# Moving the round trip of the softmax row maxima through DRAM from the sync engine's queue to the ScalarE queue

A Trainium2 kernel in raw Bass, reviewed for correctness before it was run.

## The reference

~~~python
import numpy as np
import jax
import jax.numpy as jnp
def _softmax(x, axis=-1):
    return jax.nn.softmax(x, axis=axis)
def _gelu(x):
    return jax.nn.gelu(x, approximate=True)
def _silu(x):
    return jax.nn.silu(x)
def _sigmoid(x):
    return jax.nn.sigmoid(x)
def _layernorm(x, axis=-1, eps=1e-05):
    m = jnp.mean(x, axis=axis, keepdims=True)
    v = jnp.var(x, axis=axis, keepdims=True)
    return (x - m) / jnp.sqrt(v + eps)
def _scatter_add(tgt, idx, src, axis=0):
    return tgt.at[idx].add(src)
def _segment_sum(src, seg, n):
    return jax.ops.segment_sum(src, seg, n)
kernel_name = 'mk_adaln_d1_jaxref_r8_a4953c'
def setup_inputs(seed: int=0):
    np.random.seed(seed)
    _w = jnp.asarray
    def _L0_attn_setup():
        import jax, jax.numpy as jnp
        import numpy as np
        import math
        DIM_EMBD = 128
        N_HEADS = 16
        DIM_HEAD = DIM_EMBD // N_HEADS
        LAMBDA_INIT = 0.8
        EPS = 1e-05
        key = jax.random.key(seed)
        ks = jax.random.split(key, 9)
        B, N = (2, 256)
        d2 = 2 * DIM_HEAD * N_HEADS
        xavier = lambda k, shp: jax.random.uniform(k, shp, jnp.float32, -1.0, 1.0) * math.sqrt(6.0 / (shp[0] + shp[1]))
        return {'X': jax.random.normal(ks[0], (B, N, DIM_EMBD), jnp.float32), 'W_q': xavier(ks[1], (d2, DIM_EMBD)), 'W_k': xavier(ks[2], (d2, DIM_EMBD)), 'W_v': xavier(ks[3], (d2, DIM_EMBD)), 'W_o': xavier(ks[4], (DIM_EMBD, d2)), 'lambda_q1': jax.random.normal(ks[5], (N_HEADS, DIM_HEAD), jnp.float32), 'lambda_k1': jax.random.normal(ks[6], (N_HEADS, DIM_HEAD), jnp.float32), 'lambda_q2': jax.random.normal(ks[7], (N_HEADS, DIM_HEAD), jnp.float32), 'lambda_k2': jax.random.normal(ks[8], (N_HEADS, DIM_HEAD), jnp.float32), 'rms_scale': jnp.ones((2 * DIM_HEAD,), jnp.float32)}
    _L0_attn_in = _L0_attn_setup()
    def _L0_ffn_setup():
        import jax, jax.numpy as jnp
        import numpy as np
        TOP_K = 2
        NUM_EXPERTS = 8
        B, T, H, F = (4, 256, 128, 512)
        key = jax.random.key(seed)
        ks = jax.random.split(key, 6)
        s_in = 1.0 / np.sqrt(H)
        s_ff = 1.0 / np.sqrt(F)
        return {'x': jax.random.normal(ks[0], (B, T, H), dtype=jnp.float32), 'router_w': jax.random.normal(ks[1], (NUM_EXPERTS, H), dtype=jnp.float32) * s_in, 'router_b': jax.random.normal(ks[2], (NUM_EXPERTS,), dtype=jnp.float32) * 0.01, 'gate_w': jax.random.normal(ks[3], (NUM_EXPERTS, F, H), dtype=jnp.float32) * s_in, 'up_w': jax.random.normal(ks[4], (NUM_EXPERTS, F, H), dtype=jnp.float32) * s_in, 'down_w': jax.random.normal(ks[5], (NUM_EXPERTS, H, F), dtype=jnp.float32) * s_ff}
    _L0_ffn_in = _L0_ffn_setup()
    _L0_c = _w((lambda *s: np.random.randn(*s).astype(np.float32) * 0.05)(32, 128))
    _L0_wmod = _w((lambda *s: np.random.randn(*s).astype(np.float32) * 0.05)(128, 6 * 128) * 128 ** (-0.5))
    _d = {'L0_attn_X': _L0_attn_in['X'], 'L0_attn_W_q': _L0_attn_in['W_q'], 'L0_attn_W_k': _L0_attn_in['W_k'], 'L0_attn_W_v': _L0_attn_in['W_v'], 'L0_attn_W_o': _L0_attn_in['W_o'], 'L0_attn_lambda_q1': _L0_attn_in['lambda_q1'], 'L0_attn_lambda_k1': _L0_attn_in['lambda_k1'], 'L0_attn_lambda_q2': _L0_attn_in['lambda_q2'], 'L0_attn_lambda_k2': _L0_attn_in['lambda_k2'], 'L0_attn_rms_scale': _L0_attn_in['rms_scale'], 'L0_ffn_router_w': _L0_ffn_in['router_w'], 'L0_ffn_router_b': _L0_ffn_in['router_b'], 'L0_ffn_gate_w': _L0_ffn_in['gate_w'], 'L0_ffn_up_w': _L0_ffn_in['up_w'], 'L0_ffn_down_w': _L0_ffn_in['down_w'], 'L0_c': _L0_c, 'L0_wmod': _L0_wmod}
    _x0 = _d['L0_attn_X']
    _d['L0_attn_X'] = jax.random.normal(jax.random.fold_in(jax.random.key(seed), 1), (32, 256, 128), dtype=_x0.dtype)
    del _x0
    return _d
def reference(L0_attn_X, L0_attn_W_q, L0_attn_W_k, L0_attn_W_v, L0_attn_W_o, L0_attn_lambda_q1, L0_attn_lambda_k1, L0_attn_lambda_q2, L0_attn_lambda_k2, L0_attn_rms_scale, L0_ffn_router_w, L0_ffn_router_b, L0_ffn_gate_w, L0_ffn_up_w, L0_ffn_down_w, L0_c, L0_wmod):
    def _L0_attn_ref(X, W_q, W_k, W_v, W_o, lambda_q1, lambda_k1, lambda_q2, lambda_k2, rms_scale):
        import jax, jax.numpy as jnp
        import numpy as np
        import math
        DIM_EMBD = 128
        N_HEADS = 16
        DIM_HEAD = DIM_EMBD // N_HEADS
        LAMBDA_INIT = 0.8
        EPS = 1e-05
        B, N, _ = X.shape
        H, dh = (N_HEADS, DIM_HEAD)
        def split_heads(Y):
            return Y.reshape(B, N, H, 2 * dh).transpose(0, 2, 1, 3)
        Q = split_heads(X @ W_q.T)
        K = split_heads(X @ W_k.T)
        V = split_heads(X @ W_v.T)
        Q1, Q2 = (Q[..., :dh], Q[..., dh:])
        K1, K2 = (K[..., :dh], K[..., dh:])
        lam = jnp.exp(jnp.sum(lambda_q1 * lambda_k1, -1)) - jnp.exp(jnp.sum(lambda_q2 * lambda_k2, -1)) + LAMBDA_INIT
        lam = lam[None, :, None, None]
        scaling = 1.0 / math.sqrt(dh)
        causal = jnp.tril(jnp.ones((N, N), jnp.bool_))
        neg_inf = jnp.float32(-jnp.inf)
        A1 = jnp.einsum('bhqd,bhkd->bhqk', Q1, K1) * scaling
        A2 = jnp.einsum('bhqd,bhkd->bhqk', Q2, K2) * scaling
        A1 = jnp.where(causal, A1, neg_inf)
        A2 = jnp.where(causal, A2, neg_inf)
        attn = jax.nn.softmax(A1, -1) - lam * jax.nn.softmax(A2, -1)
        O = jnp.einsum('bhqk,bhkd->bhqd', attn, V)
        rms = jnp.sqrt(jnp.mean(O * O, -1, keepdims=True) + EPS)
        O = O / rms * rms_scale * (1.0 - LAMBDA_INIT)
        O = O.transpose(0, 2, 1, 3).reshape(B, N, H * 2 * dh)
        return O @ W_o.T
    def _L0_ffn_ref(x, router_w, router_b, gate_w, up_w, down_w):
        import jax, jax.numpy as jnp
        import numpy as np
        TOP_K = 2
        NUM_EXPERTS = 8
        B, T, H, F = (4, 256, 128, 512)
        logits = jnp.einsum('bth,eh->bte', x, router_w) + router_b
        topv, topi = jax.lax.top_k(logits, TOP_K)
        gates = jax.nn.softmax(topv, axis=-1)
        def body(acc, inputs):
            e, gw, uw, dw = inputs
            w = jnp.sum(gates * (topi == e), axis=-1)
            h = jax.nn.silu(jnp.einsum('bth,fh->btf', x, gw)) * jnp.einsum('bth,fh->btf', x, uw)
            y = jnp.einsum('btf,hf->bth', h, dw)
            return (acc + y * w[..., None], None)
        init = jnp.zeros_like(x)
        xs = (jnp.arange(NUM_EXPERTS), gate_w, up_w, down_w)
        out, _ = jax.lax.scan(body, init, xs)
        return out
    x = L0_attn_X
    mod = (_silu(L0_c) @ L0_wmod).reshape(L0_c.shape[0], 6, 1, -1)
    sa, ca, ga, sb, cb, gb = (mod[:, 0], mod[:, 1], mod[:, 2], mod[:, 3], mod[:, 4], mod[:, 5])
    ga = (2 * (ga >= 0) - 1) * jnp.maximum(jnp.abs(ga), 0.25)
    gb = (2 * (gb >= 0) - 1) * jnp.maximum(jnp.abs(gb), 0.25)
    h = _layernorm(x, axis=-1) * (1 + ca) + sa
    x = x + ga * _L0_attn_ref(h, L0_attn_W_q, L0_attn_W_k, L0_attn_W_v, L0_attn_W_o, L0_attn_lambda_q1, L0_attn_lambda_k1, L0_attn_lambda_q2, L0_attn_lambda_k2, L0_attn_rms_scale)
    h = _layernorm(x, axis=-1) * (1 + cb) + sb
    x = x + gb * _L0_ffn_ref(h, L0_ffn_router_w, L0_ffn_router_b, L0_ffn_gate_w, L0_ffn_up_w, L0_ffn_down_w)
    return x
_drawn_inputs = setup_inputs
def setup_inputs(seed=0):
    import zlib
    import numpy as np
    out = dict(_drawn_inputs(seed))
    spreads = {'L0_attn_rms_scale': (1.0, 0.6)}
    factors = {'L0_ffn_router_b': 22.641}
    for name, (base, spread) in spreads.items():
        noise = np.random.default_rng([zlib.crc32(name.encode()), seed]).standard_normal(out[name].shape)
        drawn = base * np.exp(spread * noise) if base else spread * noise
        out[name] = jnp.asarray(drawn.astype(out[name].dtype))
    for name, factor in factors.items():
        out[name] = (out[name] * factor).astype(out[name].dtype)
    return out
~~~

## The kernel before

This version passed the check below.

Parts that the change does not touch are left out, as marked.

~~~python
import concourse.bass as bass
from concourse import mybir
from contextlib import ExitStack
import numpy as np
F32 = mybir.dt.float32
BF16 = mybir.dt.bfloat16
I32 = mybir.dt.int32
U32 = mybir.dt.uint32
ALU = mybir.AluOpType
ACT = mybir.ActivationFunctionType
AX = mybir.AxisListType
P = 128
NB, SEQ, DIM = 32, 256, 128
NH, DH = 16, 8
NT = SEQ // P
NE, FF = 8, 512
FCH = FF // P
TILES = NB * NT
HU = NH // 2
EPS = 1e-5
LAMBDA_INIT = 0.8
SCALE = DH ** -0.5
NEG = -1e30
SLOTS = 6
HALF_ROWS = SLOTS * DH
QK_ROWS = 2 * HALF_ROWS
MAX_ROWS = 2 * 3
ALL_ROWS = QK_ROWS + MAX_ROWS
Q_SLOTS = (0, 0, 0, 1, 1, 2)
K_RUNS = ((0, 3), (3, 2), (5, 1))
VW = 32
ROUTED = 2 * NB * SEQ
REGION = NB * SEQ + P
RING = 8
GROUP, FIN_RING = 2, 4
FFN_TILES = -(-(ROUTED // P + NE - 1) // RING) * RING
LAST_PADS = FFN_TILES - ROUTED // P + 1
SORTED_ROWS = NE * REGION + LAST_PADS * P
RW = DIM + 2
SKIPPED = 1 << 20
BANK = 512
PAIRS = NH // 2
NBANKS = 3 * PAIRS
SETUP_SILU, SETUP_LAM, SETUP_ROWS, SETUP_DONE = 3, 5, 16, 18
ROUTE_DIFF, ROUTE_BOTH, ROUTE_CARRY, ROUTE_ROWS, ROUTE_STEPS = 6, 9, 12, 16, 17
NEWTON = 13
# ... lines 47 to 70 left out
def adaln_block(nc, x, w_qk, w_v, w_o, lambdas, rms_col, router_w, router_b, gate_w, up_w, down_w,
                c_t, w_mod, max_ones, ident, mask_q, before, iota, ramp, pair_no, tile_no, filler, out):
    ctx = ExitStack()
    with ctx:
        def sb(name, shape, dt=F32):
            return ctx.enter_context(nc.sbuf_tensor(name, shape, dt))
        def ps(name, shape, dt=F32):
            return ctx.enter_context(nc.psum_tensor(name, shape, dt))
        def sem(name):
            return ctx.enter_context(nc.semaphore(name))
        def ev(name, per=1):
            return Event(sem(name), per)
        def dram(name, shape, dt=F32):
            return nc.dram_tensor(name, shape, dt, kind="Internal").ap()
# ... lines 85 to 138 left out
        NV = NT * NH + 2 * NT
# ... lines 140 to 201 left out
        NSAVE = SLOTS + 3
        parts_saved = ev("parts_saved", 16 * NSAVE)
        NLOAD = 1 + 2 * len(K_RUNS)
# ... lines 205 to 212 left out
        nm_saved = ev("nm_saved", 32)
        nm_loaded = [ev(f"nm_loaded{w}", 16) for w in range(2)]
        exp_ps = ev("exp_ps", NBANKS)
        exp_done = ev("exp_done", NBANKS)
# ... lines 217 to 262 left out
        CONSTS = 19
        LEAD, TAIL = 4, 3
        FIRST_FULL, LAST_FULL = TAIL + 2, NB - 1 - LEAD
        LOOPED = (LAST_FULL - FIRST_FULL + 1) // 2 * 2
# ... lines 267 to 279 left out
        MISC0 = [(ht_ready, 1, 2), (r_ready, 1, 2), (r_ready, 2, 2), (on2_ready, 4, -1),
                 (v_ready, 1, 1), (on2_ready, 1, 0)]
        MISC1 = [(ont_ready, 1, -2), (nmt_ready, 2, 0), (attn_scaled, 1, -2), (on2_ready, 3, -1), (h2t_ready, 1, -3),
                 (route, 1, -3), (nmt_ready, 1, 1), (route, ROUTE_CARRY, -3), (on2_ready, 2, 0)]
        def mix_free(pe, i, bank, turn):
            readers = (MISC0, MISC1)[bank]
# ... lines 286 to 315 left out
        NF = GROUP * NT * DIM
        fin_in = (qt[:].rearrange("p a h k -> p (a h k)").bitcast(F32)[:, 0:FIN_RING * 2 * NF]
                  .rearrange("p (a j c) -> p a j c", a=FIN_RING, j=2))
        fin_out = pair_view[:, 0:FIN_RING * NF].rearrange("p (a c) -> p a c", a=FIN_RING)
# ... lines 320 to 351 left out
        TABLE_STEPS = 17
        def ffn_sp(sp):
            sp.wait_ge(tables, 1)
            for e in range(NE):
                start = sp.value_load(endi[0:1, e:e + 1], min_val=0, max_val=SORTED_ROWS - LAST_PADS * P)
                if e < NE - 1:
                    sp.dma_start(rows_sorted[bass.ds(start, P), :], fill[:, :]).then_inc(filled, 16)
                else:
                    sp.dma_start(rows_sorted[bass.ds(start, LAST_PADS * P), :].rearrange("(m p) r -> p m r", p=P),
                                 fill[:].unsqueeze(1).to_broadcast([P, LAST_PADS, RW])).then_inc(filled, 16)
            sp.wait_ge(tables, TABLE_STEPS)
# ... lines 363 to 366 left out
            def load(j):
                if not t_active(j):
                    return
                if not (j.static and j.c < RING):
                    sp.wait_ge(pairs_stored[j.slot], 16 * j.turn)
                row = sp.value_load(tile_row[0:1, bass.ds(j.n, 1)], min_val=0, max_val=SORTED_ROWS - P)
                sp.dma_start(rows_in[:, j.slot, :], rows_sorted[bass.ds(row, P), :]).then_inc(rows_loaded[j.slot], 16)
            for c in range(RING):
                load(Tile(None, c))
# ... lines 376 to 380 left out
            def final(g):
                if not g.static:
                    sp.wait_ge(fin_done, (g.n - FIN_RING) + 1)
                for j in range(2):
                    sp.dma_start(fin_in[:, g.slot, j, :].rearrange("p (t c) -> p t c", c=DIM),
                                 pair_out[bass.ds(g.n * GROUP * SEQ + j * NB * SEQ, GROUP * SEQ), :]
                                 .rearrange("(t p) c -> p t c", p=P)).then_inc(fin_loaded[g.slot], 16)
                sp.dma_start(fin_gb[:, g.slot, :, :],
                             mod_rows[bass.ds(g.n * GROUP, GROUP), 3 * DIM:4 * DIM].unsqueeze(0)
                             .to_broadcast([P, GROUP, DIM])).then_inc(fin_loaded[g.slot], 16)
            groups(sp, final)
        def ffn_products(pe):
            pe.wait_ge(ffn_w_loaded, 48)
            pe.wait_ge(tables, TABLE_STEPS)
            def body(j):
# ... lines 396 to 400 left out
                if t_active(j):
                    w0 = pe.value_load(tile_exp[0:1, bass.ds(j.n, 1)], min_val=0, max_val=(NE - 1) * FF)
                    t_wait(pe, row_t_ready, j)
                    t_wait(pe, gate_done, j.plus(-2))
                    nc.tensor.matmul(p_gate[:, j.c % 2, :], rows_t[:, j.c % 2, :], wg[:, bass.ds(w0, FF)],
                                     start=True, stop=True).then_inc(gate_ps, 1)
                    t_wait(pe, hid_ready, j.plus(-2))
                    nc.tensor.matmul(p_up[:, j.c % 2, :], rows_t[:, j.c % 2, :], wu[:, bass.ds(w0, FF)],
                                     start=True, stop=True).then_inc(up_ps, 1)
                if t_active(jt):
# ... lines 411 to 415 left out
                if t_active(jd):
                    w0 = pe.value_load(tile_exp[0:1, bass.ds(jd.n, 1)], min_val=0, max_val=(NE - 1) * FF)
                    t_wait(pe, hid_t_ready, jd)
                    t_wait(pe, rows_ready, jd.plus(-1))
                    for f in range(FCH):
                        m = nc.tensor.matmul(p_down, hid_t[:, jd.c % 2, f * P:(f + 1) * P],
                                             wd[:, bass.ds(w0 + f * P, P)], start=(f == 0), stop=(f == FCH - 1))
                    m.then_inc(down_ps, 1)
            tiles(pe, body)
        def ffn_activations(act):
# ... lines 426 to 438 left out
            def final(g):
                act.wait_ge(fin_done, g.n + 1)
                act.dma_start(out[bass.ds(g.n * GROUP, GROUP)].rearrange("a (t p) c -> p (a t) c", p=P),
                              fin_out[:, g.slot, :].rearrange("p (t c) -> p t c", c=DIM)).then_inc(fin_stored[g.slot], 16)
            groups(act, final)
            for r in range(FIN_RING):
                act.wait_ge(fin_stored[r], 16 * (NB // GROUP // FIN_RING))
        def ffn_vector(dve):
            V = nc.vector
# ... lines 448 to 497 left out
        def ffn_pool(pool):
            def store(j):
                t_wait(pool, rows_ready, j)
                settle(pool)
                nc.gpsimd.indirect_dma_start(pair_out, bass.IndirectOffsetOnAxis(rows_in[:, j.slot, DIM:DIM + 1].bitcast(U32), 0),
                                             rows_out[:, j.slot, :], None, bounds_check=ROUTED - 1, oob_is_err=False
                                             ).then_inc(pairs_stored[j.slot], 16)
# ... lines 505 to 507 left out
                for c in range(RING):
                    store(Tile(reg, c))
            def final(g):
                pool.wait_ge(fin_step, 2 * g.n + 2)
                nc.gpsimd.tensor_tensor(fin_out[:, g.slot, :], fin_out[:, g.slot, :],
                                        xres[:, bass.ds(g.n * GROUP * SEQ, GROUP * SEQ)], ALU.add).then_inc(fin_done, 1)
            groups(pool, final)
        @block.sync
        def _(sp):
            for dst, src in ((ct[:], c_t), (w_mod_sb, w_mod)):
                sp.dma_start(dst, src).then_inc(cond_loaded, 16)
            for j in range(4):
                sp.dma_start(lamv[:, j, :], lambdas[j]).then_inc(consts_loaded, 16)
            for dst, src in ((idf[:], ident), (maskf, mask_q), (beforef, before), (iota8[:], iota),
                             (wqk[:], w_qk), (wv[:], w_v), (wo[:], w_o), (rmsc[:], rms_col), (rw[:], router_w),
                             (rb[:], router_b), (posm_ramp[:], ramp), (pairno[:], pair_no), (tileno[:], tile_no),
                             (fill[:], filler)):
                sp.dma_start(dst, src).then_inc(consts_loaded, 16)
            sp.dma_start(kt[QK_ROWS:ALL_ROWS, :, :, :, :].rearrange("p a t h k -> p a t (h k)").bitcast(I32),
                         max_ones).then_inc(consts_loaded, 16)
            def body(i):
                b = i.plus(4)
                if active(b):
                    wait(sp, stats1, b.plus(-2), 1)
                    sp.dma_start(xres[:, bass.ds(b.n * SEQ, SEQ)].rearrange("p (t c) -> p t c", t=NT),
                                 x[bass.ds(b.n, 1)].rearrange("a (t p) c -> p (a t) c", p=P)
                                 ).then_inc(x_loaded[b.par].sem, 16)
                if i.static and i.c == 1 - LEAD:
                    sp.wait_ge(setup_v, SETUP_ROWS)
                    sp.dma_start(mod_rows.rearrange("b (j c) -> b j c", j=4), mrow[:, :, :]).then_inc(mods_saved, 16)
                b = i.plus(1)
                if active(b):
                    load_unit(b, 1)
                b = i
                if active(b):
                    move_max(b, 1)
                b = i.plus(2)
                if active(b):
                    wait(sp, l_ready, b)
                    for s, part in enumerate(Q_SLOTS):
                        buf = (part_h, part_m, part_l)[part]
                        sp.dma_start(q_parts[bass.ds(b.n, 1), :, s, :, :, :].rearrange("a t d h k -> (a d h) t k"),
                                     buf[:, 0, :].rearrange("p (t k) -> p t k", t=2)
                                     ).then_inc(parts_saved.sem, 16)
                    for part, buf in enumerate((part_h, part_m, part_l)):
                        sp.dma_start(k_parts[bass.ds(b.n, 1), :, part, :, :, :].rearrange("a t d h k -> (a d h) t k"),
                                     buf[:, 1, :].rearrange("p (t k) -> p t k", t=2)
                                     ).then_inc(parts_saved.sem, 16)
                    wait(sp, parts_saved, b)
                    load_unit(b, 0)
                b = i.plus(1)
                if active(b):
                    move_max(b, 0)
                b = i.plus(-1)
                if active(b):
                    if b.static and b.c == 0:
                        sp.wait_ge(mods_saved, 16)
                    wait(sp, h2_step, b.plus(-2))
                    sp.dma_start(mods[:, b.par, :, :],
                                 mod_rows[bass.ds(b.n, 1), 0:3 * DIM].rearrange("a (j c) -> a j c", j=3)
                                 .to_broadcast([P, 3, DIM])).then_inc(mods_loaded[b.par].sem, 16)
            def load_unit(b, w):
                slot = 2 * b.par + w
                wait(sp, exp_ps, b.plus(-2), NBANKS // 2 * (w + 1))
                wait(sp, parts_saved, b)
                sp.dma_start(qt[0:QK_ROWS, slot, :, :],
                             q_parts[bass.ds(b.n, 1), :, :, :, w * HU:(w + 1) * HU, :]
                             .rearrange("a t s d h k -> (a t s d) h k")).then_inc(unit_loaded[w].sem, 16)
                for t in range(2):
                    for s0, ns in K_RUNS:
                        r0 = t * HALF_ROWS + s0 * DH
                        sp.dma_start(kt[r0:r0 + ns * DH, slot, t, :, :],
                                     k_parts[bass.ds(b.n, 1), t, 0:ns, :, w * HU:(w + 1) * HU, :]
                                     .rearrange("a s d h k -> (a s d) h k")).then_inc(unit_loaded[w].sem, 16)
            def move_max(b, w):
                wait(sp, nmt_ready, b, w + 1)
                sp.dma_start(max_parts[bass.ds(b.n, 1), w].rearrange("a r h k -> (a r h) k"),
                             nmt[:, w, :]).then_inc(nm_saved.sem, 16)
                wait(sp, nm_saved, b, 16 * (w + 1))
                sp.dma_start(qt[QK_ROWS:ALL_ROWS, 2 * b.par + w, :, :],
                             max_parts[bass.ds(b.n, 1), w].rearrange("a r h k -> (a r) h k")
                             ).then_inc(nm_loaded[w].sem, 16)
            iterations(sp, body)
            ffn_sp(sp)
        @block.tensor
        def _(pe):
            pe.wait_ge(setup_v, SETUP_SILU)
            for j in range(2):
                m = nc.tensor.matmul(p_mix[:, 0, j * NB:(j + 1) * NB], w_mod_sb[:, j * DIM:(j + 1) * DIM],
                                     silu_t[:, 2, :], start=True, stop=True)
            nc.tensor.matmul(p_max[0:NB, 0, 0:2 * DIM], silu_t[:, 2, :], w_mod_sb[:, 2 * DIM:4 * DIM], start=True, stop=True)
            m = nc.tensor.matmul(p_max[0:NB, 1, 0:2 * DIM], silu_t[:, 2, :], w_mod_sb[:, 4 * DIM:6 * DIM], start=True, stop=True)
            m.then_inc(setup_t, 1)
            pe.wait_ge(setup_v, SETUP_DONE)
            pe.wait_ge(setup_a, 2)
            def scores_for_max(b, h, n, rows):
                w, h8, bank = h // HU, h % HU, n % 2
                slot = 2 * b.par + w
                if n in (0, NBANKS // 2):
                    wait(pe, unit_loaded[w], b)
                if n >= 2:
                    wait(pe, max_done, b, n - 1)
                else:
                    wait(pe, max_done, b.plus(-1), NBANKS - 1 + n)
                if rows == 1:
                    for t in range(2):
                        nc.tensor.matmul(p_max[:, bank, t * SEQ:(t + 1) * SEQ], qt[0:QK_ROWS, slot, h8, P:SEQ],
                                         kt[0:QK_ROWS, slot, t, h8, :], start=(t == 0), stop=False)
                    m = nc.tensor.matmul(p_max[:, bank, :].rearrange("p (t k) -> p t k", t=2)[:, :, P:SEQ], idb[:],
                                         mask4[:, 0:2, :], start=False, stop=True)
                else:
                    for hh in range(2):
                        for t in range(2):
                            c = (2 * t + hh) * P
                            nc.tensor.matmul(p_max[:, bank, c:c + P], qt[0:QK_ROWS, slot, h8 - 1 + hh, 0:P],
                                             kt[0:QK_ROWS, slot, t, h8 - 1 + hh, 0:P],
                                             start=(t == 0 and hh == 0), stop=False)
                    m = nc.tensor.matmul(p_max[:, bank, :].rearrange("p (j k) -> p j k", j=4), idb[:], mask4[:],
                                         start=False, stop=True)
                m.then_inc(max_ps.sem, 1)
            def scores_for_exp(b, h, n, tile):
                w, h8, bank = h // HU, h % HU, n % 3
                slot = 2 * b.par + w
                if n in (0, NBANKS // 2):
                    wait(pe, nm_loaded[w], b)
                if n >= 3:
                    wait(pe, exp_done, b, n - 2)
                else:
                    wait(pe, exp_done, b.plus(-1), NBANKS - 2 + n)
                if tile == 0:
                    for t in range(2):
                        m = nc.tensor.matmul(p_exp[:, bank, t * SEQ:(t + 1) * SEQ], kt[0:ALL_ROWS, slot, t, h8, 0:P],
                                             qt[0:ALL_ROWS, slot, h8, :], start=True, stop=True)
                else:
                    for hh in range(2):
                        for t in range(2):
                            c = (2 * hh + t) * P
                            m = nc.tensor.matmul(p_exp[:, bank, c:c + P], kt[0:ALL_ROWS, slot, t, h8 - 1 + hh, P:SEQ],
                                                 qt[0:ALL_ROWS, slot, h8 - 1 + hh, P:SEQ], start=True, stop=True)
                m.then_inc(exp_ps.sem, 1)
            def outputs(b, g):
# ... lines 649 to 653 left out
                for tile in range(NT):
                    n = SEQ if tile == 0 else P
                    for j in range(4):
                        src = (probs[:, g % 2, j // 2, (j % 2) * SEQ:(j % 2 + 1) * SEQ] if tile == 0
                               else probs[:, g % 2, 2, j * P:(j + 1) * P])
                        m = nc.tensor.matmul(p_out[32 * j:32 * j + 32, g % 2, SEQ - n:SEQ],
                                             v[:, b.par, tile, 2 * g + j // 2, :], src,
                                             start=(tile == 0), stop=(tile == 1))
                m.then_inc(pv_done.sem, 1)
# ... lines 663 to 668 left out
            def project(i, b, j, turn):
                mix_free(pe, i, 0, turn)
                for t in range(2):
                    m = nc.tensor.matmul(p_mix[:, 0, t * SEQ:(t + 1) * SEQ], wqk[:, 2 * j + t, :], ht[:, b.par, :],
                                         start=True, stop=True)
                m.then_inc(proj_ps.sem, 1)
# ... lines 675 to 683 left out
            def body(i):
                bA, bV, b1, b2, bC, bW, bR = (i.plus(d) for d in (2, 1, 1, 0, -1, -2, -3))
                for s in range(NH):
                    n = s + s // 2
                    if active(b1):
                        scores_for_max(b1, s, n, 1)
                    if active(b2):
                        scores_for_exp(b2, s, n, 0)
                    if active(b1) and s % 2:
                        scores_for_max(b1, s, n + 1, 0)
                    if active(b2) and s % 2:
                        scores_for_exp(b2, s, n + 1, 1)
# ... lines 696 to 736 left out
                    if s == 7 and active(bR):
                        mix_free(pe, i, 1, 4)
                        wait(pe, h2_step, bR)
                        for tile in range(NT):
                            m = nc.tensor.transpose(p_mix[:, 1, tile * P:(tile + 1) * P], h2[:, bR.par, 0, tile, 0:DIM], idf[:])
                        m.then_inc(h2t_ps.sem, 1)
                    if s == 8 and active(bR):
# ... lines 744 to 749 left out
                    if s == 8 and active(bV):
                        mix_free(pe, i, 0, 4)
                        wait(pe, ht_ready, bV)
                        for tile in range(NT):
                            m = nc.tensor.matmul(p_mix[:, 0, tile * SEQ:(tile + 1) * SEQ],
                                                 ht[:, bV.par, tile * P:(tile + 1) * P], wv[:], start=True, stop=True)
                        m.then_inc(v_ps.sem, 1)
                    if s == 10 and active(b1):
                        max_to_rows(i, b1, 0, 1, 6)
                    if s == 11 and active(bR):
                        mix_free(pe, i, 1, 7)
# ... lines 761 to 766 left out
                                                 start=(tile == 0), stop=(tile == NT - 1))
                        m.then_inc(rank_ps.sem, 1)
                    if s == 12 and active(b2):
                        outputs_to_rows(i, b2, 0, 0, 0, 5)
                    if s == 14 and active(b2):
                        outputs_to_rows(i, b2, 0, 1, 1, 8)
            iterations(pe, body)
            ffn_products(pe)
        @block.scalar
        def _(act):
            act.wait_ge(cond_loaded, 32)
            nc.scalar.activation(silu_t[:, 0, :], ct[:], ACT.Exp, scale=-1.0).then_inc(setup_a, 1)
            act.wait_ge(setup_v, SETUP_LAM)
            nc.scalar.activation(lams[:], lams[:], ACT.Exp).then_inc(setup_a, 1)
            for dst, src in ((wg, gate_w), (wu, up_w), (wd, down_w)):
                act.dma_start(dst[:], src).then_inc(ffn_w_loaded, 16)
            act.wait_ge(setup_v, SETUP_DONE)
            act.wait_ge(setup_g, 2)
            def copy_outputs(b, q):
                wait(act, pv_done, b, 2 * (q + 1))
                wait(act, ot_ps, b.plus(-1), 2 * (q // 2 + 1))
                nc.scalar.copy(ot[:, q // 2, 2 * (q % 2):2 * (q % 2) + 2, :], p_out[:, :, :]).then_inc(ot_ready.sem, 1)
            def exp_bank(b, n):
                g, k = n // 3, n % 3
                wait(act, exp_ps, b, n + 1)
                if k == 0:
                    wait(act, pv_done, b, g - 1) if g >= 2 else wait(act, pv_done, b.plus(-1), PAIRS - 1 + g)
                nc.scalar.activation(probs[:, g % 2, k, :], p_exp[:, k, :], ACT.Exp, scale=SCALE).then_inc(exp_done.sem, 1)
            def copy_max(b, w, bank):
                wait(act, nm_ps, b, w + 1)
                wait(act, nm_saved, b.plus(-1), 16 * (w + 1))
                pm = p_mix[:, bank, 0:P].bitcast(BF16)
                nc.scalar.copy(nmt[:, w, :], pm[0:MAX_ROWS * HU, :]).then_inc(nmt_ready.sem, 1)
            def high_part(b, j):
                wait(act, proj_ps, b, j + 1)
                wait(act, parts_saved, b.plus(-1))
                nc.scalar.copy(part_h[:, j, :], p_mix[:, 0, :]).then_inc(h_ready.sem, 1)
            def middle_part(b, j):
                wait(act, r_ready, b, j + 1)
                nc.scalar.copy(part_m[:, j, :], rest[:, j, :]).then_inc(m_ready.sem, 1)
            def body(i):
                bL, bA, bV, b1, b2, bC, bW, bR = (i.plus(d) for d in (3, 2, 1, 1, 0, -1, -2, -3))
                for s in range(NH):
                    if active(b2):
                        exp_bank(b2, s + s // 2)
                        if s % 2:
                            exp_bank(b2, s + s // 2 + 1)
                    if s == 0 and active(bA):
                        act.wait_ge(newton, NEWTON * (i.n + LEAD - 1))
                        wait(act, xt_ps, bA.plus(-1))
                        settle(act)
                        for tile in range(NT):
                            c = NT * NH + tile
                            nc.scalar.activation(xn[:, tile, :], xres[:, bass.ds(bA.n * SEQ + tile * DIM, DIM)], ACT.Identity,
                                                 bias=neg_mr[:, tile:tile + 1], scale=rstd[:, c:c + 1]).then_inc(xn_ready.sem, 1)
                    if s == 1 and active(bA):
                        wait(act, xt_ps, bA)
                        wait(act, v_ps, bA.plus(-2))
                        nc.scalar.activation(ht[:, bA.par, :], p_mix[:, 0, 0:SEQ], ACT.Identity,
                                             bias=sa_t[:, bass.ds(bA.n, 1)], scale=ca_t[:, bass.ds(bA.n, 1)]
                                             ).then_inc(ht_ready.sem, 1)
                    if s == 1 and active(bW):
                        wait(act, ont_ps, bW)
                        nc.scalar.copy(ont[:].rearrange("p a k -> p (a k)"), p_mix[:, 1, :]).then_inc(ont_ready.sem, 1)
                    if s == 2 and active(bA):
                        high_part(bA, 0)
                    if s == 2 and active(b2):
# ... lines 834 to 838 left out
                    if s == 3 and active(bR):
                        act.wait_ge(newton, NEWTON * (i.n + LEAD - 1))
                        if not (bR.static and bR.c < 2):
                            wait_half(act, scattered[bR.par], bR.plus(-2))
                        wait(act, h2t_ps, bR.plus(-2))
                        wait(act, h2_copied, bR.plus(-2))
                        settle(act)
                        for tile in range(NT):
                            c = NT * NH + NT + tile
                            nc.scalar.activation(h2[:, bR.par, 0, tile, 0:DIM], xres[:, bass.ds(bR.n * SEQ + tile * DIM, DIM)],
                                                 ACT.Identity, bias=neg_mr[:, NT + tile:NT + tile + 1],
                                                 scale=rstd[:, c:c + 1]).then_inc(xn2_ready.sem, 1)
                    if s == 4 and active(bA):
                        middle_part(bA, 0)
                    if s == 4 and active(bA):
                        high_part(bA, 1)
                    if s == 6 and active(bA):
                        middle_part(bA, 1)
                    if s == 7 and active(bR):
                        wait(act, h2t_ps, bR)
                        nc.scalar.copy(h2t[:], p_mix[:, 1, 0:SEQ]).then_inc(h2t_ready.sem, 1)
                    if s == 8 and active(bR):
                        wait(act, h2_step, bR)
                        nc.scalar.copy(h2[:, bR.par, 1, :, 0:DIM], h2[:, bR.par, 0, :, 0:DIM]).then_inc(h2_copied.sem, 1)
                    if s == 8 and active(bV):
                        wait(act, v_ps, bV)
                        wait(act, pv_done, bV.plus(-2))
                        nc.scalar.copy(v[:, bV.par, :, :, 0:2 * DH].rearrange("p t h d -> p (t h) d"),
                                       p_mix[:, 0, :].rearrange("p (j d) -> p j d", d=2 * DH)).then_inc(v_ready.sem, 1)
                    if s == 10 and active(bR):
                        wait(act, route, bR, ROUTE_DIFF)
                        nc.scalar.activation(gexp[:], gdiff[:], ACT.Exp).then_inc(gexp_ready.sem, 1)
                    if s == 10 and active(b1):
                        copy_max(b1, 0, 1)
            iterations(act, body)
            ffn_activations(act)
        @block.vector
        def _(dve):
            count = [0]
            def step(ins):
                count[0] += 1
                ins.then_inc(setup_v, 1)
                dve.wait_ge(setup_v, count[0])
            V = nc.vector
            V.memset(onesb[:], 1.0)
            V.memset(rstd[:], 1.0)
            V.memset(rms_ss[:], 1.0)
            V.memset(mvs[:], 1.0)
            V.memset(var[:], 1.0)
            dve.wait_ge(setup_a, 1)
            step(V.tensor_scalar(silu_t[:, 0, :], silu_t[:, 0, :], 1.0, None, ALU.add))
            step(V.reciprocal(silu_t[:, 1, :], silu_t[:, 0, :]))
            step(V.tensor_tensor(silu_t[:, 2, :], silu_t[:, 1, :], ct[:], ALU.mult))
            assert count[0] == SETUP_SILU
            dve.wait_ge(consts_loaded, 16 * CONSTS)
            for j in range(2):
                last = V.tensor_tensor(lamv[:, 2 * j, :], lamv[:, 2 * j, :], lamv[:, 2 * j + 1, :], ALU.mult)
            step(last)
            for j in range(2):
                last = V.reduce_sum(lams[:, j, :], lamv[:, 2 * j, :].rearrange("p (h d) -> p h d", d=DH), AX.X)
            step(last)
            assert count[0] == SETUP_LAM
            V.tensor_copy(idb[:], idf[:])
            V.tensor_copy(beforeb[:], beforef)
            for j in range(4):
                V.tensor_copy(mask4[:, j, :], maskf)
            V.tensor_copy(carry[:], posm_ramp[:])
            step(V.tensor_scalar(wo[:], wo[:], rmsc[:, 0:1], 1.0 - LAMBDA_INIT, ALU.mult, ALU.mult))
# ... lines 907 to 970 left out
            def statistics(b, which, event):
                for tile in range(NT):
                    V.bn_stats(stats[:, which, tile, :], xres[:, bass.ds(b.n * SEQ + tile * DIM, DIM)]).then_inc(event.sem, 1)
            def mean_and_variance(b, which, event, tile):
                wait(dve, event, b, tile + 1)
# ... lines 976 to 1014 left out
            def body(i):
                bL, bA, bV, b1, b2, bC, bW, bR = (i.plus(d) for d in (3, 2, 1, 1, 0, -1, -2, -3))
                for s in range(NH):
                    n = s + s // 2
                    if active(b1):
                        take_max(b1, s, n, 1)
                    if s == 0:
                        if active(b2):
# ... lines 1023 to 1039 left out
                    if s == 4 and active(bW):
                        wait(dve, wo_ps, bW)
                        wait_half(dve, mods_loaded[bW.par], bW)
                        wait(dve, x1_ready, bW.plus(-1))
                        V.tensor_tensor(xtmp[:], p_mix[:, 1, 0:SEQ].rearrange("p (t c) -> p t c", t=NT),
                                        mods[:, bW.par, 0:1, :].to_broadcast([P, NT, DIM]), ALU.mult).then_inc(attn_scaled.sem, 1)
                    if s == 4 and active(bL):
                        wait_half(dve, x_loaded[bL.par], bL)
                        settle(dve)
                        statistics(bL, 0, stats1)
# ... lines 1050 to 1057 left out
                    if s == 8:
                        if active(b1):
                            minus_max(b1, 0, 0)
                        if active(bW):
                            wait(dve, x1_ready, bW)
                            settle(dve)
                            statistics(bW, 1, stats2)
                        for k in range(1, 4):
                            if active(b1):
                                minus_max(b1, 0, k)
                            if k < 3 and active(bW):
                                mean_and_variance(bW, 1, stats2, k - 1)
# ... lines 1070 to 1113 left out
                    if s == 13:
                        hrow = h2[:, bR.par].rearrange("p j t r -> p (j t) r")
                        if active(bR):
                            wait(dve, route, bR, 11)
# ... lines 1118 to 1126 left out
                        if active(bR):
                            wait(dve, route, bR, 15)
                            V.tensor_copy(idx[:, bR.par, :], posf[:]).then_inc(route.sem, 1)
                    if s == 14:
                        for k in range(3):
# ... lines 1132 to 1134 left out
                    if s == 15:
# ... lines 1136 to 1139 left out
                        inverse_roots(i, [10])
                    if active(b1) and s % 2:
                        take_max(b1, s, n + 1, 0)
                    if s == 15:
                        inverse_roots(i, [11, 12])
# ... lines 1145 to 1147 left out
        def _(pool):
            G = nc.gpsimd
# ... lines 1150 to 1152 left out
            G.memset(v[:, :, :, :, 2 * DH:2 * DH + 1], 1.0).then_inc(setup_g, 1)
            G.memset(kt[0:QK_ROWS].rearrange("p a t h k -> p (a t h k)").bitcast(F32), 0.0)
            def mask_bank(b, n):
                g, k = n // 3, n % 3
# ... lines 1157 to 1166 left out
            def body(i):
                bA, b2, bC, bW, bR = (i.plus(d) for d in (2, 0, -1, -2, -3))
                for s in range(NH):
# ... lines 1170 to 1173 left out
                    if s == 4 and active(bR):
                        wait(pool, xn2_ready, bR)
                        wait_half(pool, mods_loaded[bR.par], bR)
                        hb = h2[:, bR.par, 0, :, 0:DIM]
                        G.tensor_tensor(hb, hb, mods[:, bR.par, 1:2, :].to_broadcast([P, NT, DIM]), ALU.mult).then_inc(h2_step.sem, 1)
                    if s == 5 and active(bR):
                        wait(pool, h2_step, bR, 1)
                        hb = h2[:, bR.par, 0, :, 0:DIM]
                        G.tensor_tensor(hb, hb, mods[:, bR.par, 2:3, :].to_broadcast([P, NT, DIM]), ALU.add).then_inc(h2_step.sem, 1)
                    if s in (5, 7) and active(bA):
                        low_part(bA, (s - 5) // 2)
                    if s == 6 and active(bW):
                        wait(pool, attn_scaled, bW)
                        xb = xres[:, bass.ds(bW.n * SEQ, SEQ)]
                        G.tensor_tensor(xb, xb, xtmp[:].rearrange("p t c -> p (t c)"), ALU.add).then_inc(x1_ready.sem, 1)
                    if s == 8 and active(bC):
# ... lines 1190 to 1197 left out
                    if s in (13, 14, 15) and active(bR):
                        for k in {13: (0,), 14: (1,), 15: (2, 3)}[s]:
# ... lines 1200 to 1203 left out
                            G.indirect_dma_start(rows_sorted, bass.IndirectOffsetOnAxis(idx[:, bR.par, k:k + 1].bitcast(U32), 0),
                                                 h2[:, bR.par, k // NT, k % NT, :], None).then_inc(scattered[bR.par].sem, 16)
            iterations(pool, body)
            ffn_pool(pool)
def kernel(L0_attn_X, L0_attn_W_q, L0_attn_W_k, L0_attn_W_v, L0_attn_W_o, L0_attn_lambda_q1, L0_attn_lambda_k1,
# ... lines 1209 to 1224 left out
    arrays = {
# ... lines 1226 to 1231 left out
        "rms_col": lay(np.tile(lay(L0_attn_rms_scale), P // (2 * DH)).reshape(P, 1)),
# ... lines 1233 to 1250 left out
    args = {n: nc.dram_tensor(f"in_{n}", a.shape, mybir.dt.from_np(a.dtype), kind="ExternalInput").ap()
            for n, a in arrays.items()}
    out = nc.dram_tensor("out_dram", (NB, SEQ, DIM), F32, kind="ExternalOutput").ap()
# ... lines 1254 to 1257 left out
~~~

## The change

The negated row maxima of each half block go from `nmt` to `max_parts` in DRAM and come back as the extra contraction rows of `qt`. The sync engine used to issue both transfers inside `move_max`, so its stream stalled there between the unit loads. The change splits the helper into `save_max` and `load_max` and issues both from ScalarE, which produces `nmt` itself. Each load sits three slots after its save, so exponentials cover the store's latency and the sync engine is free to run its other loads.

~~~diff
--- before.py
+++ after.py
@@ -537,11 +537,8 @@
                     sp.dma_start(mod_rows.rearrange("b (j c) -> b j c", j=4), mrow[:, :, :]).then_inc(mods_saved, 16)
                 b = i.plus(1)
                 if active(b):
                     load_unit(b, 1)
-                b = i
-                if active(b):
-                    move_max(b, 1)
                 b = i.plus(2)
                 if active(b):
                     wait(sp, l_ready, b)
                     for s, part in enumerate(Q_SLOTS):
@@ -554,11 +551,8 @@
                                      buf[:, 1, :].rearrange("p (t k) -> p t k", t=2)
                                      ).then_inc(parts_saved.sem, 16)
                     wait(sp, parts_saved, b)
                     load_unit(b, 0)
-                b = i.plus(1)
-                if active(b):
-                    move_max(b, 0)
                 b = i.plus(-1)
                 if active(b):
                     if b.static and b.c == 0:
                         sp.wait_ge(mods_saved, 16)
@@ -578,16 +572,8 @@
                         r0 = t * HALF_ROWS + s0 * DH
                         sp.dma_start(kt[r0:r0 + ns * DH, slot, t, :, :],
                                      k_parts[bass.ds(b.n, 1), t, 0:ns, :, w * HU:(w + 1) * HU, :]
                                      .rearrange("a s d h k -> (a s d) h k")).then_inc(unit_loaded[w].sem, 16)
-            def move_max(b, w):
-                wait(sp, nmt_ready, b, w + 1)
-                sp.dma_start(max_parts[bass.ds(b.n, 1), w].rearrange("a r h k -> (a r h) k"),
-                             nmt[:, w, :]).then_inc(nm_saved.sem, 16)
-                wait(sp, nm_saved, b, 16 * (w + 1))
-                sp.dma_start(qt[QK_ROWS:ALL_ROWS, 2 * b.par + w, :, :],
-                             max_parts[bass.ds(b.n, 1), w].rearrange("a r h k -> (a r) h k")
-                             ).then_inc(nm_loaded[w].sem, 16)
             iterations(sp, body)
             ffn_sp(sp)
         @block.tensor
         def _(pe):
@@ -796,8 +782,17 @@
                 wait(act, nm_ps, b, w + 1)
                 wait(act, nm_saved, b.plus(-1), 16 * (w + 1))
                 pm = p_mix[:, bank, 0:P].bitcast(BF16)
                 nc.scalar.copy(nmt[:, w, :], pm[0:MAX_ROWS * HU, :]).then_inc(nmt_ready.sem, 1)
+            def save_max(b, w):
+                wait(act, nmt_ready, b, w + 1)
+                act.dma_start(max_parts[bass.ds(b.n, 1), w].rearrange("a r h k -> (a r h) k"),
+                              nmt[:, w, :]).then_inc(nm_saved.sem, 16)
+            def load_max(b, w):
+                wait(act, nm_saved, b, 16 * (w + 1))
+                act.dma_start(qt[QK_ROWS:ALL_ROWS, 2 * b.par + w, :, :],
+                              max_parts[bass.ds(b.n, 1), w].rearrange("a r h k -> (a r) h k")
+                              ).then_inc(nm_loaded[w].sem, 16)
             def high_part(b, j):
                 wait(act, proj_ps, b, j + 1)
                 wait(act, parts_saved, b.plus(-1))
                 nc.scalar.copy(part_h[:, j, :], p_mix[:, 0, :]).then_inc(h_ready.sem, 1)
@@ -869,8 +864,16 @@
                         wait(act, route, bR, ROUTE_DIFF)
                         nc.scalar.activation(gexp[:], gdiff[:], ACT.Exp).then_inc(gexp_ready.sem, 1)
                     if s == 10 and active(b1):
                         copy_max(b1, 0, 1)
+                    if s == 2 and active(b2):
+                        save_max(b2, 1)
+                    if s == 5 and active(b2):
+                        load_max(b2, 1)
+                    if s == 10 and active(b1):
+                        save_max(b1, 0)
+                    if s == 13 and active(b1):
+                        load_max(b1, 0)
             iterations(act, body)
             ffn_activations(act)
         @block.vector
         def _(dve):
~~~

## The check

The check is the build for the chip, then a run in the instruction-level simulator with its race detector on. The run must end, and the outputs must be finite and agree with the reference within bounds. The ways it can end:

A. it passes
B. a data race: two accesses to the same memory (SBUF, PSUM or DRAM) that nothing orders, a PSUM bank conflict among them
C. a semaphore race: a wait that different increments can meet, or an increment or clear that is not ordered with a wait and can change what the wait sees
D. deadlock or hang: instructions wait on each other for ever, whether the build finds the cycle, the simulator stops, or the run times out
E. NaN or inf turns up in an output or on the way
F. wrong values: finite, but they differ from the reference by more than the check allows
G. a read of memory that was never written or still holds another tile's data, or an access out of bounds
H. the build refuses the kernel: no space, an operand or instruction that the hardware rules do not allow, or a check of the builder such as low-precision accumulation
I. the chip stops the program with an error

## The review, before the run

**`nmt`: copy, then store.** ScalarE writes it in `copy_max`. `save_max` then waits on its own completion with `wait(act, nmt_ready, b, w + 1)` before the DMA reads it. The next overwrite waits for `nm_saved` of `b.plus(-1)`, and ScalarE has already met that value in `load_max`. Safe.

The copy must precede the save in ScalarE's own stream. For w=0 both are at s == 10, copy first. For w=1 the copy's line is not shown. The elided body of `if s == 2 and active(b2)` cannot be `copy_outputs`, because `pv_done` of 2 needs exp banks 0 to 5. The only `copy_max` still missing is `(b2, 1, ...)`, and `MISC1` puts `(nmt_ready, 2, 0)` second. The save at the end of s == 2 therefore follows it.

**`max_parts`: RAW in DRAM.** `load_max` waits for `nm_saved` at 32b + 16(w+1). ScalarE's order is save(i,1), load(i,1), save(i+1,0), load(i+1,0). Each save is fully waited for before the next is issued, so no two stores share the semaphore in flight.

**`qt[QK_ROWS:ALL_ROWS]`: WAR.** The sync engine used to get this order from `load_unit`'s `exp_ps` wait. ScalarE now needs its own.
- The slot's previous readers are the exp matmuls of b-2.
- `load_max(b1, 0)` in iteration i targets block i+1, so those readers belong to block i-1. ScalarE waited for all 24 of its banks in iteration i-1.
- `load_max(b2, 1)` overwrites rows of block i-2, finished earlier still.
- `load_unit` writes partitions 0..95 and this DMA writes 96..101, so the two are disjoint.

**`nm_loaded[w]`: increments against PE's wait.** PE waits at n = 0 and n = 12. Before load(i+1,0) at s == 13, ScalarE has seen `exp_ps` of block i reach 21, so PE has passed its n = 0 wait for block i. Before load(i,1), block i-1 is complete, so PE has passed that block's n = 12 wait. Neither wait can be met by the wrong DMA.

**Waits lost on the sync engine.** The `nmt_ready` waits also paced `load_unit`.
- `load_unit(i+2, 0)` still waits for `exp_ps` of block i to reach 12. PE reaches that only after its s = 0 wait on `unit_loaded[0]` for block i+1.
- `load_unit(i+1, 1)` waits for all 24 banks of block i-1. PE's s = 8 wait on `unit_loaded[1]` for block i came before that.
- Part stores wait for `l_ready`, mods for `h2_step` and x loads for `stats1`. None of these needs the removed wait.

**Deadlock.** PE blocks at n = 12 (s = 8) for `nm_loaded[1]`. By n = 11 it has needed exp bank 8, which ScalarE does at s = 5, the slot that issues the load. ScalarE's bank 6 needs only `pv_done` 1. Bank 9 needs `pv_done` 2, and its exp must be done before PE can fill bank 12, so the first outputs already precede that point. For w=0 the load comes at s = 13 and PE needs it only in the next iteration. `load_max` itself waits on a DMA alone. No cycle.

**FFN reuse of `qt` as `fin_in`.** PE waited for the last `nm_loaded`. Its results pass through the exponentials, the projection and routing into `tables`, which the sync engine waits for. Still ordered.

**Prologue and tail.** Block 0, w=0 runs at i = -1 and w=1 at i = 0. Block 31, w=1 runs at i = 31. The `active` guards match the old ones, giving 32 trips per half: `nm_saved` ends at 1024 and each `nm_loaded` at 512.

**Build.** The access patterns are unchanged. ScalarE already issues DMAs with dynamic DRAM offsets in its `final`, and the Trainium skill's DMA page treats SP and ACT alike as HWDGE issuers. Shapes, dtypes and numerics do not change.

**Least trusted place:** the unshown body at s == 2, on which `save_max(b2, 1)` depends.

A 0.89, B 0.03, C 0.02, D 0.03, E 0.005, F 0.005, G 0.005, H 0.01, I 0.005

Forecast: A

## The result

The version failed with a semaphore race.

~~~text
SemaphoreRace: SP (I-130) increments semaphore 124:unit_loaded1 from 112 to 128 and is not ordered after PE (I-1307)'s wait for it >= 112, which can be met by SP (I-102) (incremented it to 32), SP (I-103) (incremented it to 48), SP (I-104) (incremented it to 64), SP (I-105) (incremented it to 80), SP (I-106) (incremented it to 96), SP (I-107) (incremented it to 112) and also by SP (I-103) (incremented it to 48), SP (I-104) (incremented it to 64), SP (I-105) (incremented it to 80), SP (I-106) (incremented it to 96), SP (I-107) (incremented it to 112) and this update: on hardware the wait may pass after either.
~~~

## The repair

A later version passed the same check. Against the failing version:

~~~diff
--- before.py
+++ after.py
@@ -557,18 +557,19 @@
                     if b.static and b.c == 0:
                         sp.wait_ge(mods_saved, 16)
                     wait(sp, h2_step, b.plus(-2))
                     sp.dma_start(mods[:, b.par, :, :],
                                  mod_rows[bass.ds(b.n, 1), 0:3 * DIM].rearrange("a (j c) -> a j c", j=3)
                                  .to_broadcast([P, 3, DIM])).then_inc(mods_loaded[b.par].sem, 16)
             def load_unit(b, w):
                 slot = 2 * b.par + w
                 wait(sp, exp_ps, b.plus(-2), NBANKS // 2 * (w + 1))
+                wait(sp, max_ps, b.plus(-1), NBANKS // 2 * w + 1)
                 wait(sp, parts_saved, b)
                 sp.dma_start(qt[0:QK_ROWS, slot, :, :],
                              q_parts[bass.ds(b.n, 1), :, :, :, w * HU:(w + 1) * HU, :]
                              .rearrange("a t s d h k -> (a t s d) h k")).then_inc(unit_loaded[w].sem, 16)
                 for t in range(2):
                     for s0, ns in K_RUNS:
                         r0 = t * HALF_ROWS + s0 * DH
                         sp.dma_start(kt[r0:r0 + ns * DH, slot, t, :, :],
                                      k_parts[bass.ds(b.n, 1), t, 0:ns, :, w * HU:(w + 1) * HU, :]
~~~

## Why

**The arithmetic.** `load_unit` issues one `qt` DMA and six `kt` DMAs, two halves times three `K_RUNS`. So `NLOAD` is 7, and one block adds 7 × 16 = 112 to `unit_loaded[w]`. PE's wait for at least 112 on `unit_loaded1` is therefore block 0's, made at n = 12, which is s = 8 of trip i = -1. The DMA that takes the semaphore from 112 to 128 is the eighth on it: the first DMA of `load_unit` for block 1, w = 1. The sync engine issues that at i = 0 through `b = i.plus(1)`.

**What should order the two.** It is enough that the update comes after PE has passed its wait. `load_unit` itself has two waits.
- `wait(sp, exp_ps, b.plus(-2), NBANKS // 2 * (w + 1))`: for b = 1 this names block -1. No exponential bank has to exist for it, so it holds nothing back.
- `wait(sp, parts_saved, b)`: block 1's parts were stored at i = -1, behind `l_ready`. That chain comes from block 1's projections and runs through ScalarE's `high_part` and `middle_part`, which ScalarE reaches at s = 2 to 6 of that trip. It does not pass through PE's n = 12 wait, as the tool's verdict confirms.

Neither orders the update after the wait, nor does the `stats1` wait of trip 0's x load, which block 2's statistics at DVE's s = 4 of trip -1 meet. As far as these waits go, the check does not take I-102's increment as landed before I-130 is issued. The wait can be met without I-102, with I-130 supplying the missing 16. Those are the two sets the message lists.

**What ordered it before.** The old sync stream at i = -1 ended its K and Q work with `move_max(b, 0)` for block 0. Its first line was `wait(sp, nmt_ready, b, w + 1)`. That value comes from `copy_max(b1, 0, 1)`, which waits on `nm_ps` after PE's `max_to_rows(i, b1, 0, 1, 6)` at s = 10, past the s = 8 wait. Program order on the sync engine carried this to `load_unit(1, 1)` in the next trip. Moving `move_max` to ScalarE removed the edge.

**Why only at the start.** From i = 1 on, `load_unit(i+1, 1)` waits for all 24 exponential banks of block i-1. PE produces the last of them at s = 15 of trip i-1, after the s = 8 wait for block i.

**The repair.** One line does it: `wait(sp, max_ps, b.plus(-1), NBANKS // 2 * w + 1)`. For b = 1, w = 1 it asks for 13 score banks of block 0. The thirteenth is n = 12, whose matmuls stand behind PE's wait on `unit_loaded[1]` in the same stream. For w = 0 it asks for bank n = 0, just behind the `unit_loaded[0]` wait. This cures the fault, because the increment is now really ordered after the wait for every block. `save_max` and `load_max` are unchanged in the repaired version, which passed, so the check found no fault in their new placement once the lost edge was replaced.

**Not settled.** The message names only `unit_loaded1`. Block 1's w = 0 load had the same empty `exp_ps` wait. The projection chain probably orders it behind PE's n = 0 wait, but no run tests the added line for w = 1 alone. The message also does not say why the DMA that took the count to 16 is missing from both sets.

## On a chip

In this kernel harm is unlikely. The Trainium skill's DMA page reports that with two DMAs in flight on one semaphore, a wait can pass before the earlier one has landed, with stale data read. Here PE could start block 0's second half on `kt` or `qt` rows not yet loaded only if a block 0 load outlasted block 1's part stores and their waits; but those stores follow it on the same queue and use all 16 engines, each of whose increments lands after its earlier writes. It was not run on a chip.

## The review in hindsight

The review asked the right question under "Waits lost on the sync engine", noting that the `nmt_ready` waits also paced `load_unit`. The step that went wrong was: "`load_unit(i+1, 1)` waits for all 24 banks of block i-1. PE's s = 8 wait on `unit_loaded[1]` for block i came before that." This is true from i = 1 on. At i = 0 block i-1 is block -1, and the wait `wait(sp, exp_ps, b.plus(-2), ...)` names a block with no banks.

The argument assumed a full pipeline without substituting the first block. The prologue paragraph checked the `active` guards and the total counts, but did not rerun the ordering arguments with empty waits.

Printed code was enough to see it. Put b = 1, w = 1 into `load_unit`: one wait vanishes, and the other leads back to block 1's projections. Then look in the old stream for what stood between `load_unit(0, 1)` and `load_unit(1, 1)` and depended on PE past n = 12. Only `move_max(b, 0)` for block 0 did. The same bullet for w = 0 rests on an equally empty wait at i = -1.

The checks of `nm_saved`, `nm_loaded` and deadlock are consistent with the repaired version passing.

## What to carry to other kernels

When a blocking wait leaves an engine's stream, list every later semaphore increment in that stream and ask what now orders it after the previous consumer's wait. Redo the argument for the first blocks: a wait on block b-2 orders nothing when b is 0 or 1, even if it is ample in steady state. Before a second DMA batch is issued on the same semaphore by an engine that has not itself waited for the first batch on it, look for a wait showing that the consumer has passed its wait for the first batch; putting the batches in separate buffers is not enough.
